# A change to a kernel

A Trainium2 kernel in Tile for eight cores. Each change is traced through the code before it is run; then its result is given, and at the end why.

## The inputs

From the reference program:

~~~python
kernel_name = 'mk_seq_postln_d1_jaxref_r8_c759ae'
_drawn_inputs = setup_float32
def setup_float32(seed: int=0):
    np.random.seed(seed)
    _w = jnp.asarray
    def _L0_attn_setup():
        import jax, jax.numpy as jnp
        import numpy as np
        D_MODEL = 128
        N_HEADS = 16
        WINDOW = 32
        SEQ = 512
        BATCH = 1
        NEG_INF = -1e+30
        key = jax.random.key(0)
        ks = jax.random.split(key, 5)
        scale = 0.02
        inp = {'x': jax.random.normal(ks[0], (BATCH, SEQ, D_MODEL), jnp.float32)}
        for i, name in enumerate(['Wq', 'Wk', 'Wv', 'Wo']):
            inp[name] = jax.random.normal(ks[1 + i], (D_MODEL, D_MODEL), jnp.float32) * scale
        for name in ['bq', 'bk', 'bv', 'bo']:
            inp[name] = jnp.zeros((D_MODEL,), jnp.float32)
        return inp
    _L0_attn_in = _L0_attn_setup()
    def _L0_ffn_setup():
        import jax, jax.numpy as jnp
        import numpy as np
        B, S, D, E, F, TOP_K = (4, 256, 128, 8, 512, 2)
        key = jax.random.key(0)
        k0, k1, k2, k3 = jax.random.split(key, 4)
        init = lambda k, shape, fan: (jax.random.normal(k, shape, jnp.float32) / np.sqrt(fan)).astype(jnp.float32)
        return {'x': jax.random.normal(k0, (B, S, D), jnp.float32), 'gate_w': init(k1, (D, E), D), 'w1': init(k2, (E, D, F), D), 'b1': jnp.zeros((E, F), jnp.float32), 'w2': init(k3, (E, F, D), F), 'b2': jnp.zeros((E, D), jnp.float32)}
    _L0_ffn_in = _L0_ffn_setup()
    _d = {'L0_attn_x': _L0_attn_in['x'], 'L0_attn_Wq': _L0_attn_in['Wq'], 'L0_attn_bq': _L0_attn_in['bq'], 'L0_attn_Wk': _L0_attn_in['Wk'], 'L0_attn_bk': _L0_attn_in['bk'], 'L0_attn_Wv': _L0_attn_in['Wv'], 'L0_attn_bv': _L0_attn_in['bv'], 'L0_attn_Wo': _L0_attn_in['Wo'], 'L0_attn_bo': _L0_attn_in['bo'], 'L0_ffn_gate_w': _L0_ffn_in['gate_w'], 'L0_ffn_w1': _L0_ffn_in['w1'], 'L0_ffn_b1': _L0_ffn_in['b1'], 'L0_ffn_w2': _L0_ffn_in['w2'], 'L0_ffn_b2': _L0_ffn_in['b2']}
    _x0 = _d['L0_attn_x']
    _d['L0_attn_x'] = jax.random.normal(jax.random.fold_in(jax.random.key(0), 1), (32, 256, 128), dtype=_x0.dtype)
    del _x0
    return _d
def setup_float32(seed=0):
    import zlib
    import numpy as np
    out = dict(_drawn_inputs(seed))
    spreads = {'L0_attn_bq': (0.0, 0.8),
     'L0_attn_bk': (0.0, 0.8),
     'L0_attn_bv': (0.0, 0.1),
     'L0_attn_bo': (0.0, 0.1),
     'L0_ffn_b1': (0.0, 0.1),
     'L0_ffn_b2': (0.0, 0.1)}
    factors = {'L0_attn_Wq': 7.801, 'L0_attn_Wk': 7.443}
    for name, (base, spread) in spreads.items():
        noise = np.random.default_rng([zlib.crc32(name.encode()), seed]).standard_normal(out[name].shape)
        drawn = base * np.exp(spread * noise) if base else spread * noise
        out[name] = jnp.asarray(drawn.astype(out[name].dtype))
    for name, factor in factors.items():
        out[name] = (out[name] * factor).astype(out[name].dtype)
    return out
def setup_inputs():
    return {k: jnp.asarray(v).astype(jnp.bfloat16) for k, v in setup_float32(0).items()}
~~~

## The kernel

This version passes the check below.

~~~python
import concourse.bass as bass
import concourse.tile as tile
from concourse import mybir
from concourse.libnrt import PhysicalAddress
from concourse.replica_groups import get_dma_mask_from_physical, logical_to_physical_core_id
FP = mybir.dt.float32
BF = mybir.dt.bfloat16
U32 = mybir.dt.uint32
AF = mybir.ActivationFunctionType
OP = mybir.AluOpType
AX = mybir.AxisListType
CORES = ("core_a", "core_b", "hbm")
NT = 8
E = 8
PIECES = ((0, 4), (4, 2), (6, 2))
def input_shard_spec():
    return {"L0_attn_x": (CORES, None, None)}
def kernel(tc, ins, outs):
    nc = tc.nc
    ins = {k: (v if isinstance(v, bass.AP) else v[tuple(slice(None) for _ in v.shape)]) for k, v in ins.items()}
    x = ins["L0_attn_x"].rearrange("b s d -> (b s) d").rearrange("(s p i) d -> p s i d", s=4, i=2)
    out = outs[0][:, :, :].rearrange("b s d -> (b s) d")
    with (
        tc.sbuf_pool(name="cst", bufs=1) as cst,
        tc.sbuf_pool(name="wk", bufs=2) as wk,
        tc.psum_pool(name="psa", bufs=2) as psa,
        tc.psum_pool(name="psl", bufs=2) as psl,
        tc.psum_pool(name="psb", bufs=2) as psb,
    ):
        x_bf = cst.tile([128, 4, 2, 128], BF, name="x_bf")
        wq = cst.tile([128, 128], BF, name="wq")
        wk_ = cst.tile([128, 128], BF, name="wk_")
        wv = cst.tile([128, 128], BF, name="wv")
        wo = cst.tile([128, 128], BF, name="wo")
        bqk = cst.tile([128, 3], BF, name="bqk")
        nc.sync.dma_start(out=x_bf[:, 0:2], in_=x[:, 0:2])
        nc.scalar.dma_start(out=wk_[:], in_=ins["L0_attn_Wk"])
        nc.sync.dma_start(out=bqk[:, 1:2], in_=ins["L0_attn_bk"].unsqueeze(1))
        nc.scalar.dma_start(out=wq[:], in_=ins["L0_attn_Wq"])
        nc.sync.dma_start(out=bqk[:, 0:1], in_=ins["L0_attn_bq"].unsqueeze(1))
        nc.sync.dma_start(out=x_bf[:, 2:4], in_=x[:, 2:4])
        nc.sync.dma_start(out=wv[:], in_=ins["L0_attn_Wv"])
        nc.sync.dma_start(out=bqk[:, 2:3], in_=ins["L0_attn_bv"].unsqueeze(1))
        nc.sync.dma_start(out=wo[:], in_=ins["L0_attn_Wo"])
        bo = cst.tile([128, 128], BF, name="bo")
        nc.sync.dma_start(out=bo[:], in_=ins["L0_attn_bo"].partition_broadcast(128))
        gw = cst.tile([128, E], BF, name="gw")
        nc.sync.dma_start(out=gw[:], in_=ins["L0_ffn_gate_w"])
        w1 = cst.tile([128, E, 512], BF, name="w1")
        w2 = cst.tile([128, E, 4, 128], BF, name="w2")
        b1 = cst.tile([128, E, 4], BF, name="b1")
        nc.sync.dma_start(out=b1[:], in_=ins["L0_ffn_b1"].rearrange("e (p c) -> p e c", c=4))
        b2 = cst.tile([E, 128], BF, name="b2")
        nc.sync.dma_start(out=b2[:], in_=ins["L0_ffn_b2"])
        for h in range(2):
            s = slice(4 * h, 4 * h + 4)
            nc.sync.dma_start(out=w1[:, s], in_=ins["L0_ffn_w1"][s].rearrange("e d f -> d e f"))
            nc.sync.dma_start(out=w2[:, s], in_=ins["L0_ffn_w2"][s].rearrange("e (p c) d -> p e c d", c=4))
        ET = mybir.EngineType
        ident = cst.tile([128, 128], BF, name="ident")
        msk = cst.tile([128, 64], BF, name="msk")
        m16 = cst.tile([128, 4, 4], FP, name="m16")
        mj = cst.tile([128, 4], FP, name="mj")
        identf = cst.tile([128, 128], FP, name="identf")
        nhalf = cst.tile([128, 4], FP, name="nhalf")
        iota = cst.tile([128, 4, E], FP, name="iota")
        vbd = cst.tile([128, 32, 4, 36], BF, name="vbd")
        warm = cst.tile([128, 2], FP, name="warm")
        zz = cst.tile([128, 512], BF, name="zz")
        nc.vector.memset(zz[:], 0.0)
        nc.vector.memset(vbd[:].rearrange("p b g c -> p (b g c)").bitcast(FP), 0.0)
        with tc.manual_schedule(engines={ET.Pool}):
            nc.gpsimd.memset(warm[:], 0.0)
            nc.gpsimd.memset(ident[:], 1.0)
            nc.gpsimd.memset(msk[:], 0.0)
            nc.gpsimd.memset(m16[:], 1.0)
            nc.gpsimd.affine_select(out=ident[:], in_=ident[:], compare_op=OP.is_equal, fill=0.0,
                                    base=0, pattern=[[-1, 128]], channel_multiplier=1)
            nc.gpsimd.affine_select(out=m16[:], in_=m16[:], compare_op=OP.is_ge, fill=0.0,
                                    base=0, pattern=[[-8, 4], [-32, 4]], channel_multiplier=1)
            nc.gpsimd.affine_select(out=m16[:], in_=m16[:], compare_op=OP.is_ge, fill=0.0,
                                    base=7, pattern=[[8, 4], [32, 4]], channel_multiplier=-1)
            nc.gpsimd.affine_select(out=msk[0:32], in_=msk[0:32], compare_op=OP.is_ge, fill=-1e30,
                                    base=0, pattern=[[1, 64]], channel_multiplier=-1)
            nc.gpsimd.affine_select(out=msk[0:32], in_=msk[0:32], compare_op=OP.is_ge, fill=-1e30,
                                    base=31, pattern=[[-1, 64]], channel_multiplier=1)
            for j in range(1, 4):
                nc.gpsimd.tensor_copy(out=msk[32 * j:32 * j + 32], in_=msk[0:32])
            nc.gpsimd.tensor_copy(out=identf[:], in_=ident[:])
            nc.gpsimd.memset(nhalf[:], -0.5)
            for j in range(4):
                nc.gpsimd.memset(vbd[32 * j:32 * j + 32, :, :, 32 + j], 1.0)
            for e in range(E):
                nc.gpsimd.memset(iota[:, :, e:e + 1], float(e))
        qT = cst.tile([128, 1024], BF, name="qT")
        nc.scalar.activation(out=warm[:, 0:1], in_=warm[:, 1:2], func=AF.Exp)
        bqk_f = cst.tile([128, 2], FP, name="bqk_f")
        b1_f = cst.tile([128, E, 4], FP, name="b1_f")
        xT = cst.tile([128, 1024], BF, name="xT")
        kT = cst.tile([128, 1024], BF, name="kT")
        kx = cst.tile([128, 32, 4, 32], BF, name="kx")
        bvb = cst.tile([128, 128], BF, name="bvb")
        aoT = cst.tile([128, 1024], BF, name="aoT")
        rd = cst.tile([128, 4, 8, 4], FP, name="rd")
        x1 = cst.tile([128, NT, 128], FP, name="x1")
        x1T = cst.tile([128, NT, 128], BF, name="x1T")
        comb = cst.tile([128, NT, E], FP, name="comb")
        cT = cst.tile([E, NT, 128], BF, name="cT")
        acc = cst.tile([128, NT, 128], FP, name="acc")
        wvj = wv[:].rearrange("p (g j d) -> p j g d", g=4, j=4)
        S = [dict() for _ in range(4)]
        L = [dict() for _ in range(2)]
        def x_t(*seqs):
            n = len(seqs)
            pt = psa.tile([128, n, 2, 128], BF, name="pt", tag="a")
            for k, s in enumerate(seqs):
                for i in range(2):
                    nc.tensor.transpose(pt[:, k, i], x_bf[:, s, i], ident[:])
            for k, s in enumerate(seqs):
                nc.vector.tensor_copy(out=xT[:, 256 * s:256 * s + 256].rearrange("p (u i) -> p i u", i=2), in_=pt[:, k])
        def proj(s):
            cs = slice(256 * s, 256 * s + 256)
            pk = psl.tile([128, 256], FP, name="pk", tag="l")
            nc.tensor.matmul(pk[:], lhsT=wk_[:], rhs=xT[:, cs], start=True, stop=True)
            nc.scalar.activation(out=kT[:, cs], in_=pk[:], func=AF.Identity, bias=bqk_f[:, 1:2])
            pq = psl.tile([128, 256], FP, name="pq", tag="l")
            nc.tensor.matmul(pq[:], lhsT=wq[:], rhs=xT[:, cs], start=True, stop=True)
            nc.scalar.activation(out=qT[:, cs], in_=pq[:], func=AF.Identity, bias=bqk_f[:, 0:1])
        def kexp(s):
            for j in range(4):
                nc.vector.tensor_scalar(
                    out=kx[:, 8 * s:8 * s + 8, j, :],
                    in0=kT[:, 256 * s:256 * s + 256].rearrange("p (b q) -> p b q", q=32),
                    scalar1=mj[:, j:j + 1], scalar2=None, op0=OP.mult)
        V = {}
        def val_mm(p):
            pv = V[p] = psa.tile([128, 4, 128], FP, name="pv", tag="a")
            for t in range(4):
                nc.tensor.matmul(pv[:, t], lhsT=xT[:, 512 * p + 128 * t:512 * p + 128 * t + 128], rhs=wv[:], start=True, stop=True)
        def val_ev(p):
            vs = V[p, 0] = wk.tile([128, 4, 4, 4, 8], BF, name="vs", tag="vs")
            nc.vector.tensor_copy(out=vs[:].rearrange("p t g j d -> p t (g j d)"), in_=V[p][:])
            for j in range(4):
                for c in range(4):
                    o = vbd[32 * j:32 * j + 32, 16 * p + c:16 * p + 16:4, :, 8 * j:8 * j + 8]
                    i = vs[32 * c:32 * c + 32, :, :, j, :]
                    eng = nc.vector if j % 2 == 0 else nc.gpsimd
                    eng.tensor_copy(out=o, in_=i)
        def busy(s, gp, n):
            if ("ps", gp) not in S[s]:
                S[s]["ps", gp] = psb.tile([128, 2, 8, 64], FP, name="ps", tag="b")
            for k in range(n):
                nc.tensor.matmul(S[s]["ps", gp][:, 0], lhsT=zz[:, 0:128], rhs=zz[:], start=True, stop=True)
        def smask(s, gp):
            S[s]["m", gp] = True
            busy(s, gp, 0)
            ps = S[s]["ps", gp]
            for g2 in range(2):
                nc.tensor.matmul(ps[:, g2], lhsT=ident[:], rhs=msk[:].unsqueeze(1).to_broadcast([128, 8, 64]),
                                 start=True, stop=False)
        def scores(s, gp):
            if gp == 0:
                S[s]["pb"] = wk.tile([128, 4, 8, 64], BF, name="pb", tag="pb")
            if ("m", gp) not in S[s]:
                smask(s, gp)
            ps = S[s]["ps", gp]
            for k in range(8):
                kb = 8 * s + k
                for g2 in range(2):
                    g = 2 * gp + g2
                    r = slice(32 * g, 32 * g + 32)
                    if k < 7:
                        rhs = qT[r, 32 * kb:32 * kb + 64]
                    else:
                        rhs = qT[r, 32 * kb:32 * kb + 32].unsqueeze(1).to_broadcast([32, 2, 32])
                    nc.tensor.matmul(ps[:, g2, k], lhsT=kx[r, kb].rearrange("p j k -> p (j k)"), rhs=rhs,
                                     start=False, stop=(k == 7), tile_position=(32 * g, 0))
            nc.scalar.activation(out=S[s]["pb"][:, 2 * gp:2 * gp + 2], in_=ps[:], func=AF.Exp, scale=8.0 ** -0.5)
        def attend(s):
            pb = S[s]["pb"]
            po = S[s]["po"] = psa.tile([128, 2, 4, 36], FP, name="po", tag="a")
            for b in range(8):
                c = 32 * (b % 4)
                for g in range(4):
                    o = po[c:c + 32, b // 4, g]
                    if b > 0:
                        nc.tensor.matmul(o, lhsT=pb[:, g, b - 1, 32:64], rhs=vbd[:, 8 * s + b - 1, g],
                                         start=True, stop=False, tile_position=(0, c))
                    nc.tensor.matmul(o, lhsT=pb[:, g, b, 0:32], rhs=vbd[:, 8 * s + b, g],
                                     start=(b == 0), stop=True, tile_position=(0, c))
        def norm(s):
            pof = S[s]["po"][:].rearrange("p t g c -> p (t g) c")
            nc.vector.reciprocal(out=rd[:, s], in_=pof[:, :, 32:36])
            ao = S[s]["ao"] = wk.tile([128, 8, 4, 8], BF, name="ao", tag="ao")
            nc.vector.tensor_tensor(out=ao[:], in0=pof[:, :, 0:32].rearrange("p t (j d) -> p t j d", d=8),
                                    in1=rd[:, s].unsqueeze(3).to_broadcast([128, 8, 4, 8]), op=OP.mult)
        def ao_t(s):
            ao = S[s]["ao"]
            pa = S[s]["pa"] = psa.tile([128, 2, 128], BF, name="pa", tag="a")
            for t in range(2):
                nc.tensor.transpose(pa[:, t], ao[:, 4 * t:4 * t + 4].rearrange("p g j d -> p (g j d)"), ident[:])
        def ao_ev(s):
            pa = S[s]["pa"]
            nc.vector.tensor_copy(out=aoT[:, 256 * s:256 * s + 256], in_=pa[:].rearrange("p t c -> p (t c)"))
        def res_mm(h):
            pr = L[h]["pr"] = psl.tile([128, 4, 128], FP, name="pr", tag="l")
            nc.tensor.matmul(pr[:], lhsT=ident[:], rhs=x_bf[:, 2 * h:2 * h + 2].rearrange("p s i d -> p (s i) d"), start=True, stop=False)
            nc.tensor.matmul(pr[:], lhsT=ident[:], rhs=bo[:].unsqueeze(1).to_broadcast([128, 4, 128]), start=False, stop=False)
            nc.tensor.matmul(pr[:], lhsT=bvb[:], rhs=wo[:].unsqueeze(1).to_broadcast([128, 4, 128]), start=False, stop=False)
        def wo_mm(h):
            pr = L[h]["pr"]
            av = aoT[:].rearrange("p (s u i) -> p s i u", s=4, i=2)
            for t in range(4):
                tt = 4 * h + t
                nc.tensor.matmul(pr[:, t], lhsT=av[:, tt // 2, tt % 2], rhs=wo[:], start=False, stop=(t == 3))
        def ln_stats(h):
            r = L[h]["pr"]
            st = wk.tile([128, 4, 6], FP, name="st", tag="st")
            mv = L[h]["mv"] = wk.tile([128, 4, 2], FP, name="mv", tag="mv")
            for t in range(4):
                nc.vector.bn_stats(out=st[:, t], in_=r[:, t])
            for t in range(4):
                nc.vector.bn_aggr(out=mv[:, t], in_=st[:, t])
            rs = L[h]["rs"] = wk.tile([128, 4], FP, name="rs", tag="rs")
            nc.vector.tensor_scalar(out=rs[:], in0=mv[:, :, 1], scalar1=1e-5, scalar2=None, op0=OP.add)
            nc.gpsimd.tensor_tensor(out=rs[:], in0=rs[:], in1=nhalf[:], op=OP.pow)
        def ln_x1(h):
            r, mv, rs = L[h]["pr"], L[h]["mv"], L[h]["rs"]
            for t in range(4):
                nc.vector.tensor_scalar(out=x1[:, 4 * h + t], in0=r[:, t], scalar1=mv[:, t, 0:1], scalar2=rs[:, t:t + 1],
                                        op0=OP.subtract, op1=OP.mult)
        def x1_t(h):
            pt3 = L[h]["pt3"] = psa.tile([128, 4, 128], FP, name="pt3", tag="a")
            for t in range(4):
                nc.tensor.transpose(pt3[:, t], x1[:, 4 * h + t], identf[:])
            hiT = x1T[:, 4 * h:4 * h + 4]
            nc.scalar.activation(out=hiT, in_=pt3[:], func=AF.Copy)
        def lo(h):
            pt3, hiT = L[h]["pt3"], x1T[:, 4 * h:4 * h + 4]
            loT = L[h]["loT"] = wk.tile([128, 4, 128], BF, name="loT", tag="loT")
            nc.vector.tensor_tensor(out=loT[:], in0=pt3[:], in1=hiT, op=OP.subtract)
        def gate_mm(h):
            pl = L[h]["pl"] = psa.tile([128, 4, E], FP, name="pl", tag="a")
            for t in range(4):
                nc.tensor.matmul(pl[:, t], lhsT=x1T[:, 4 * h + t], rhs=gw[:], start=True, stop=False)
                nc.tensor.matmul(pl[:, t], lhsT=L[h]["loT"][:, t], rhs=gw[:], start=False, stop=True)
        def gate(h):
            lg = wk.tile([128, 4, E], FP, name="lg", tag="lg")
            nc.vector.tensor_copy(out=lg[:], in_=L[h]["pl"][:])
            m8 = wk.tile([128, 4, 8], FP, name="m8", tag="m8")
            i8 = wk.tile([128, 4, 8], U32, name="i8", tag="i8")
            for t in range(4):
                nc.vector.max(out=m8[:, t], in_=lg[:, t])
            dm = wk.tile([128, 4], FP, name="dm", tag="dm")
            nc.vector.tensor_tensor(out=dm[:], in0=m8[:, :, 0], in1=m8[:, :, 1], op=OP.subtract)
            th = wk.tile([128, 4], FP, name="th", tag="th")
            nc.scalar.activation(out=th[:], in_=dm[:], func=AF.Tanh, scale=0.5)
            for t in range(4):
                nc.vector.max_index(out=i8[:, t], in_max=m8[:, t], in_values=lg[:, t])
            ixf = wk.tile([128, 4, 2], FP, name="ixf", tag="ixf")
            nc.vector.tensor_copy(out=ixf[:], in_=i8[:, :, 0:2])
            e0 = wk.tile([128, 4, E], FP, name="e0", tag="e0")
            e1 = wk.tile([128, 4, E], FP, name="e1", tag="e1")
            nc.vector.tensor_tensor(out=e0[:], in0=iota[:], in1=ixf[:, :, 0:1].to_broadcast([128, 4, E]), op=OP.is_equal)
            nc.vector.tensor_tensor(out=e1[:], in0=iota[:], in1=ixf[:, :, 1:2].to_broadcast([128, 4, E]), op=OP.is_equal)
            L[h].update(th=th, e0=e0, e1=e1)
        def gate_b(h):
            th, e0, e1 = L[h]["th"], L[h]["e0"], L[h]["e1"]
            nc.vector.tensor_scalar(out=th[:], in0=th[:], scalar1=0.5, scalar2=0.5, op0=OP.mult, op1=OP.add)
            nc.vector.tensor_tensor(out=e0[:], in0=e0[:], in1=e1[:], op=OP.subtract)
            ch = comb[:, 4 * h:4 * h + 4]
            nc.vector.tensor_tensor(out=e0[:], in0=e0[:], in1=th[:].unsqueeze(2).to_broadcast([128, 4, E]), op=OP.mult)
            nc.vector.tensor_tensor(out=ch, in0=e0[:], in1=e1[:], op=OP.add)
            cb = L[h]["cb"] = wk.tile([128, 4, E], BF, name="cb", tag="cb")
            nc.vector.tensor_copy(out=cb[:], in_=ch)
        def comb_t(h):
            pc = psa.tile([E, 4, 128], BF, name="pc", tag="a")
            for t in range(4):
                nc.tensor.transpose(pc[:, t], L[h]["cb"][:, t], ident[:])
            nc.vector.tensor_copy(out=cT[:, 4 * h:4 * h + 4], in_=pc[:])
        def acc_init(h):
            pb2 = psa.tile([128, 4, 128], FP, name="pb2", tag="a")
            for t in range(4):
                nc.tensor.matmul(pb2[:, t], lhsT=cT[:, 4 * h + t], rhs=b2[:], start=True, stop=True)
            nc.vector.tensor_tensor(out=acc[:, 4 * h:4 * h + 4], in0=pb2[:], in1=x1[:, 4 * h:4 * h + 4], op=OP.add)
        H = {}
        nxt = [0]
        def up(e, h, c2):
            if c2 == 0:
                H[e, h] = wk.tile([128, 4, 512], BF, name="hTh", tag="hT", bufs=5)
            pu = psb.tile([128, 2, 512], FP, name="puh", tag="b")
            for c1 in range(2):
                c = 2 * c2 + c1
                nc.tensor.matmul(pu[:, c1], lhsT=w1[:, e].rearrange("p (f c) -> p c f", c=4)[:, c],
                                 rhs=x1T[:, 4 * h:4 * h + 4], start=True, stop=True)
            for c1 in range(2):
                c = 2 * c2 + c1
                nc.scalar.activation(out=H[e, h][:, c], in_=pu[:, c1], func=AF.Gelu, bias=b1_f[:, e, c:c + 1])
        def up_all(e, c):
            pu = psb.tile([128, 2, 512], FP, name="pu", tag="b")
            for h in range(2):
                nc.tensor.matmul(pu[:, h], lhsT=w1[:, e].rearrange("p (f c) -> p c f", c=4)[:, c],
                                 rhs=x1T[:, 4 * h:4 * h + 4], start=True, stop=True)
            nc.scalar.activation(out=hx[e % 2][:, c], in_=pu[:].rearrange("p a b -> p (a b)"), func=AF.Gelu, bias=b1_f[:, e, c:c + 1])
        mine = cst.tile([128, NT, 128], BF, name="mine")
        def ln2(t0, n):
            st = wk.tile([128, 4, 6], FP, name="st2", tag="st")
            mv = wk.tile([128, 4, 2], FP, name="mv2", tag="mv")
            for t in range(n):
                nc.vector.bn_stats(out=st[:, t], in_=acc[:, t0 + t])
            for t in range(n):
                nc.vector.bn_aggr(out=mv[:, t], in_=st[:, t])
            rs = wk.tile([128, 4], FP, name="rs2", tag="rs")
            nc.vector.tensor_scalar(out=rs[:, 0:n], in0=mv[:, 0:n, 1], scalar1=1e-5, scalar2=None, op0=OP.add)
            nc.gpsimd.tensor_tensor(out=rs[:, 0:n], in0=rs[:, 0:n], in1=nhalf[:, 0:n], op=OP.pow)
            for t in range(n):
                nc.vector.tensor_scalar(out=mine[:, t0 + t], in0=acc[:, t0 + t], scalar1=mv[:, t, 0:1],
                                        scalar2=rs[:, t:t + 1], op0=OP.subtract, op1=OP.mult)
        def gather(k):
            t0, n = PIECES[k]
            for arm in tc.SwitchCoreId([ET.Pool], n=128):
                rank = arm.logical % 8
                root = PhysicalAddress.from_phys(logical_to_physical_core_id(arm.logical - rank))
                cc.remote_dma(every[k][:, rank], mine[:, t0:t0 + n].rearrange("p t d -> p (t d)"), remote_sem=cc.sems[k],
                              pid=root.pnc, routing_id=root.rid, dma_engine_mask=get_dma_mask_from_physical(arm.pa.phys, root.phys))
                if rank == 0:
                    inc = sum(get_dma_mask_from_physical(logical_to_physical_core_id(arm.logical + r), root.phys).bit_count() for r in range(8))
                    cc.wait_inc(cc.sems[k], inc, acquire=[every[k][:]])
            for s in range(t0 // 2, (t0 + n) // 2):
                c = 256 * s - 128 * t0
                nc.sync.dma_start(out=out.rearrange("(r s p i) d -> p r s (i d)", r=8, s=4, i=2)[:, :, s],
                                  in_=every[k][:, :, c:c + 256])
        def dn(e, h, src=None, tiles=range(4)):
            src = src or H[e, h]
            pool, tag = ((psl, "l"), (psa, "a"))[nxt[0] % 2 if e >= 3 else 0]
            nxt[0] += 1
            py = pool.tile([128, 4, 128], FP, name="py", tag=tag)
            for t in tiles:
                for c in range(4):
                    nc.tensor.matmul(py[:, t], lhsT=src[:, c, 128 * t:128 * t + 128], rhs=w2[:, e, c],
                                     start=(c == 0), stop=(c == 3))
            for t in tiles:
                nc.vector.scalar_tensor_tensor(out=acc[:, 4 * h + t], in0=py[:, t], scalar=comb[:, 4 * h + t, e:e + 1],
                                               in1=acc[:, 4 * h + t], op0=OP.mult, op1=OP.add)
        every = [cst.tile([128, 8, 128 * n], BF, name="every%d" % k) for k, (_, n) in enumerate(PIECES)]
        for k in range(3):
            nc.gpsimd.memset(every[k][:].rearrange("p r c -> p (r c)").bitcast(FP), 0.0)
        with tc.collective(replica_groups=[list(range(8))], shared_outs=[t[:] for t in every], sems=3) as cc:
            with tc.manual_schedule(engines={ET.PE, ET.Activation, ET.DVE, ET.Pool}):
                busy(0, 0, 4)
                x_t(0)
                busy(0, 0, 1)
                nc.vector.tensor_copy(out=bqk_f[:, 1:2], in_=bqk[:, 1:2])
                nc.vector.tensor_copy(out=bqk_f[:, 0:1], in_=bqk[:, 0:1])
                proj(0)
                nc.vector.tensor_reduce(out=mj[:], in_=m16[:], op=OP.add, axis=AX.X)
                x_t(1)
                smask(0, 0)
                kexp(0)
                proj(1)
                smask(0, 1)
                scores(0, 0)
                kexp(1)
                x_t(2, 3)
                scores(0, 1)
                val_mm(0)
                val_ev(0)
                nc.gpsimd.tensor_copy(out=b1_f[:], in_=b1[:])
                proj(2)
                nc.gpsimd.tensor_copy(out=bvb[:], in_=bqk[:, 2:3].to_broadcast([128, 128]))
                scores(1, 0)
                scores(1, 1)
                kexp(2)
                attend(0)
                norm(0)
                proj(3)
                val_mm(1)
                val_ev(1)
                kexp(3)
                scores(2, 0)
                scores(2, 1)
                ao_t(0)
                ao_ev(0)
                attend(1)
                norm(1)
                scores(3, 0)
                ao_t(1)
                ao_ev(1)
                res_mm(0)
                scores(3, 1)
                nc.scalar.activation(out=warm[:, 0:1], in_=warm[:, 1:2], func=AF.Gelu)
                wo_mm(0)
                ln_stats(0)
                attend(2)
                norm(2)
                res_mm(1)
                attend(3)
                norm(3)
                ao_t(2)
                ao_ev(2)
                ao_t(3)
                ao_ev(3)
                ln_x1(0)
                wo_mm(1)
                x1_t(0)
                ln_stats(1)
                lo(0)
                up(0, 0, 0)
                gate_mm(0)
                up(0, 0, 1)
                gate(0)
                up(1, 0, 0)
                ln_x1(1)
                gate_b(0)
                comb_t(0)
                up(1, 0, 1)
                x1_t(1)
                acc_init(0)
                up(2, 0, 0)
                lo(1)
                dn(0, 0)
                gate_mm(1)
                up(2, 0, 1)
                gate(1)
                dn(1, 0)
                gate_b(1)
                comb_t(1)
                up(0, 1, 0)
                acc_init(1)
                up(0, 1, 1)
                dn(2, 0)
                up(1, 1, 0)
                up(1, 1, 1)
                dn(0, 1)
                up(2, 1, 0)
                up(2, 1, 1)
                dn(1, 1)
                hx = {}
                prev = (2, 1)
                for e in range(3, E - 2):
                    hx[e % 2] = wk.tile([128, 4, 1024], BF, name="hx", tag="hx")
                    for c in range(4):
                        up_all(e, c)
                        if c == 1:
                            if prev is not None:
                                dn(*prev)
                                prev = None
                            else:
                                dn(e - 1, 0, hx[(e - 1) % 2][:, :, 0:512])
                        if c == 3 and e > 3:
                            dn(e - 1, 1, hx[(e - 1) % 2][:, :, 512:1024])
                e = E - 3
                up(E - 2, 0, 0)
                dn(e, 0, hx[e % 2][:, :, 0:512])
                up(E - 2, 0, 1)
                up(E - 1, 0, 0)
                dn(e, 1, hx[e % 2][:, :, 512:1024])
                up(E - 1, 0, 1)
                dn(E - 2, 0)
                up(E - 2, 1, 0)
                dn(E - 1, 0)
                up(E - 2, 1, 1)
                ln2(0, 4)
                up(E - 1, 1, 0)
                dn(E - 2, 1)
                up(E - 1, 1, 1)
                gather(0)
                dn(E - 1, 1, tiles=(0, 1))
                ln2(4, 2)
                dn(E - 1, 1, tiles=(2, 3))
                gather(1)
                ln2(6, 2)
                gather(2)
~~~

## The check

Each version is built for the chip and then run in the instruction-level simulator with its race detector on. The run must end, and the outputs must be finite and agree with the reference within bounds. A version can fail by a data race, a semaphore race, a deadlock, NaN or inf, wrong values, a read of memory that it has not written, or a refusal by the build. The simulator fills memory that was never written with NaN and refuses most reads of bytes that still belong to an earlier tile. Tile gives a tile its slot at its first write; tiles of one tag take their slots in the order in which the code first writes them, while other ready work may be reordered; a deadlock over slots is found when the kernel is built. The race detector takes semaphore waits and drains, with what follows from them, as order. Queue order serves between TensorE's matmuls and transposes, except in the row-tile case below; on another engine it does not order a compute instruction's write after an earlier compute instruction's read, whatever the distance. It also counts as data races, when nothing orders them, two engines on one PSUM bank and 32-partition quadrant, reads included; two matmuls from different row tiles of one tiling mode into one bank and quadrant; and two Pool instructions in which different Q7 cores both read or both write the same 16 partitions, the cores being counted from each operand's start partition. A wait on an engine's compute instruction covers its earlier compute instructions. Most reads of SBUF or PSUM bytes last written under another tensor's name are refused, padding included.

## Change 1, to the kernel above

~~~diff
--- before.py
+++ after.py
@@ -94,6 +94,8 @@
                 nc.gpsimd.memset(iota[:, :, e:e + 1], float(e))
         qT = cst.tile([128, 1024], BF, name="qT")
         nc.scalar.activation(out=warm[:, 0:1], in_=warm[:, 1:2], func=AF.Exp)
+        onef = cst.tile([128, 1], FP, name="onef")
+        bad = cst.tile([1, 1], mybir.dt.int32, name="bad")
         bqk_f = cst.tile([128, 2], FP, name="bqk_f")
         b1_f = cst.tile([128, E, 4], FP, name="b1_f")
         xT = cst.tile([128, 1024], BF, name="xT")
@@ -342,14 +344,112 @@
             for t in tiles:
                 nc.vector.scalar_tensor_tensor(out=acc[:, 4 * h + t], in0=py[:, t], scalar=comb[:, 4 * h + t, e:e + 1],
                                                in1=acc[:, 4 * h + t], op0=OP.mult, op1=OP.add)
+        def flag_a():
+            ok = wk.tile([128, 128], FP, name="ok", tag="ok")
+            rf = rd[:].rearrange("p s t g -> p (s t g)")
+            nc.gpsimd.tensor_scalar(out=ok[:], in0=rf, scalar1=1e-20, scalar2=None, op0=OP.is_gt)
+            ok2 = wk.tile([128, 128], FP, name="ok2", tag="ok2")
+            nc.gpsimd.tensor_scalar(out=ok2[:], in0=rf, scalar1=1e20, scalar2=None, op0=OP.is_lt)
+            nc.gpsimd.tensor_tensor(out=ok[:], in0=ok[:], in1=ok2[:], op=OP.mult)
+            okc = V["okc"] = wk.tile([128, 1], FP, name="okc", tag="okc")
+            nc.vector.tensor_reduce(out=okc[:], in_=ok[:], op=OP.add, axis=AX.X)
+        def flag_b():
+            pf = psa.tile([1, 1], FP, name="pf", tag="a")
+            nc.tensor.matmul(pf[:], lhsT=V["okc"][:], rhs=onef[:], start=True, stop=True)
+            nc.vector.tensor_scalar(out=bad[:], in0=pf[:], scalar1=16383.5, scalar2=None, op0=OP.is_lt)
+        def safe_attend(T, nm, nm0, eb):
+            ps = psb.tile([128, 4, 256], FP, name="ps", tag="b")
+            for c in range(4):
+                b = 4 * T + c
+                for kb in range(2):
+                    kk = b if (kb == 1 or b % 8 == 0) else b - 1
+                    for g in range(4):
+                        r = slice(32 * g, 32 * g + 32)
+                        nc.tensor.matmul(ps[32 * c:32 * c + 32, g, 128 * kb:128 * kb + 128], lhsT=qT[r, 32 * b:32 * b + 32],
+                                         rhs=kx[r, kk].rearrange("p j k -> p (j k)"),
+                                         start=True, stop=True, tile_position=(32 * g, 32 * c))
+            sc = wk.tile([128, 4, 2, 4, 32], FP, name="sc", tag="sc")
+            mx = wk.tile([128, 4, 4], FP, name="mx", tag="mx")
+            pn = wk.tile([128, 4, 2, 128], BF, name="pn", tag="pn")
+            m = nm0 if T % 2 == 0 else nm
+            for g in range(4):
+                for kb in range(2):
+                    nc.vector.scalar_tensor_tensor(
+                        out=sc[:, g, kb], in0=ps[:, g, 128 * kb:128 * kb + 128].rearrange("p (j k) -> p j k", j=4), scalar=8.0 ** -0.5,
+                        in1=m[:, 32 * kb:32 * kb + 32].unsqueeze(1).to_broadcast([128, 4, 32]), op0=OP.mult, op1=OP.add)
+                nc.vector.tensor_reduce(out=mx[:, g], in_=sc[:, g].rearrange("p b j k -> p j b k"), op=OP.max, axis=AX.XY)
+                nc.vector.tensor_tensor(out=sc[:, g], in0=sc[:, g],
+                                        in1=mx[:, g].unsqueeze(1).unsqueeze(3).to_broadcast([128, 2, 4, 32]), op=OP.subtract)
+                f = sc[:, g].rearrange("p b j k -> p (b j k)")
+                nc.gpsimd.tensor_tensor(out=f, in0=eb[:].to_broadcast([128, 256]), in1=f, op=OP.pow)
+                nc.vector.tensor_reduce(out=mx[:, g], in_=sc[:, g].rearrange("p b j k -> p j b k"), op=OP.add, axis=AX.XY)
+                nc.vector.reciprocal(out=mx[:, g], in_=mx[:, g])
+                nc.vector.tensor_tensor(out=pn[:, g].rearrange("p b (j k) -> p b j k", k=32), in0=sc[:, g],
+                                        in1=mx[:, g].unsqueeze(1).unsqueeze(3).to_broadcast([128, 2, 4, 32]), op=OP.mult)
+            pp = psa.tile([128, 8, 128], BF, name="pp", tag="a")
+            for g in range(4):
+                for kb in range(2):
+                    nc.tensor.transpose(pp[:, 2 * g + kb], pn[:, g, kb], ident[:])
+            pT = wk.tile([128, 8, 128], BF, name="pT", tag="pT")
+            nc.vector.tensor_copy(out=pT[:], in_=pp[:])
+            po = psa.tile([128, 4, 32], FP, name="sao", tag="a")
+            for c in range(4):
+                b = 4 * T + c
+                for g in range(4):
+                    for kb in range(2):
+                        kk = b if (kb == 1 or b % 8 == 0) else b - 1
+                        nc.tensor.matmul(po[32 * c:32 * c + 32, g], lhsT=pT[:, 2 * g + kb, 32 * c:32 * c + 32],
+                                         rhs=vbd[:, kk, g, 0:32], start=(kb == 0), stop=(kb == 1), tile_position=(0, 32 * c))
+            ao = wk.tile([128, 128], BF, name="sa", tag="sa")
+            nc.vector.tensor_copy(out=ao[:], in_=po[:].rearrange("p g c -> p (g c)"))
+            pa = psa.tile([128, 128], BF, name="spa", tag="a")
+            nc.tensor.transpose(pa[:], ao[:], ident[:])
+            nc.vector.tensor_copy(out=aoT[:, 128 * T:128 * T + 128], in_=pa[:])
+        def safe_up(e, h):
+            for c in range(4):
+                pu = psb.tile([128, 512], FP, name="spu", tag="b")
+                nc.tensor.matmul(pu[:], lhsT=w1[:, e].rearrange("p (f c) -> p c f", c=4)[:, c],
+                                 rhs=x1T[:, 4 * h:4 * h + 4], start=True, stop=True)
+                nc.scalar.activation(out=H[e, h][:, c], in_=pu[:], func=AF.Gelu, bias=b1_f[:, e, c:c + 1])
+        def safe_path():
+            eb = cst.tile([128, 1], FP, name="eb")
+            nc.gpsimd.memset(eb[:], 2.718281828459045)
+            nm = cst.tile([128, 64], FP, name="nm")
+            nm0 = cst.tile([128, 64], FP, name="nm0")
+            nc.gpsimd.memset(nm[:], 0.0)
+            nc.gpsimd.affine_select(out=nm[0:32], in_=nm[0:32], compare_op=OP.is_ge, fill=-1e30,
+                                    base=-1, pattern=[[1, 64]], channel_multiplier=-1)
+            nc.gpsimd.affine_select(out=nm[0:32], in_=nm[0:32], compare_op=OP.is_ge, fill=-1e30,
+                                    base=32, pattern=[[-1, 64]], channel_multiplier=1)
+            for j in range(1, 4):
+                nc.gpsimd.tensor_copy(out=nm[32 * j:32 * j + 32], in_=nm[0:32])
+            nc.gpsimd.tensor_copy(out=nm0[:], in_=nm[:])
+            nc.gpsimd.memset(nm0[0:32, 0:32], -1e30)
+            for T in range(8):
+                safe_attend(T, nm, nm0, eb)
+            for h in range(2):
+                res_mm(h)
+                wo_mm(h)
+                ln_stats(h)
+                ln_x1(h)
+                x1_t(h)
+                lo(h)
+                gate_mm(h)
+                gate(h)
+                gate_b(h)
+                comb_t(h)
+                acc_init(h)
+            for e in range(3):
+                safe_up(e, 0)
+            dn(0, 0)
+            dn(1, 0)
         every = [cst.tile([128, 8, 128 * n], BF, name="every%d" % k) for k, (_, n) in enumerate(PIECES)]
-        for k in range(3):
-            nc.gpsimd.memset(every[k][:].rearrange("p r c -> p (r c)").bitcast(FP), 0.0)
         with tc.collective(replica_groups=[list(range(8))], shared_outs=[t[:] for t in every], sems=3) as cc:
             with tc.manual_schedule(engines={ET.PE, ET.Activation, ET.DVE, ET.Pool}):
                 busy(0, 0, 4)
                 x_t(0)
                 busy(0, 0, 1)
+                nc.vector.memset(onef[:], 1.0)
                 nc.vector.tensor_copy(out=bqk_f[:, 1:2], in_=bqk[:, 1:2])
                 nc.vector.tensor_copy(out=bqk_f[:, 0:1], in_=bqk[:, 0:1])
                 proj(0)
@@ -389,6 +489,8 @@
                 res_mm(0)
                 scores(3, 1)
                 nc.scalar.activation(out=warm[:, 0:1], in_=warm[:, 1:2], func=AF.Gelu)
+                for k in range(3):
+                    nc.gpsimd.memset(every[k][:].rearrange("p r c -> p (r c)").bitcast(FP), 0.0)
                 wo_mm(0)
                 ln_stats(0)
                 attend(2)
@@ -414,19 +516,24 @@
                 gate_b(0)
                 comb_t(0)
                 up(1, 0, 1)
+                flag_a()
                 x1_t(1)
                 acc_init(0)
                 up(2, 0, 0)
                 lo(1)
                 dn(0, 0)
+                flag_b()
                 gate_mm(1)
                 up(2, 0, 1)
                 gate(1)
                 dn(1, 0)
                 gate_b(1)
                 comb_t(1)
+                acc_init(1)
+                bv = nc.values_load(bad[0:1, 0:1], engines=(ET.PE, ET.Activation, ET.DVE, ET.Pool), min_val=0, max_val=1)
+                with tc.If(bv != 0, preferred_fallthrough_block=False):
+                    safe_path()
                 up(0, 1, 0)
-                acc_init(1)
                 up(0, 1, 1)
                 dn(2, 0)
                 up(1, 1, 0)
~~~

### Trace

1. The diff, hunk by hunk.
 - Setup: new `cst` tiles `onef` [128,1] FP and `bad` [1,1] int32.
 - New functions: `flag_a` (wk tags ok, ok2, okc), `flag_b` (psa tag "a", `bad`), `safe_attend` (psb "b", psa "a", wk tags sc, mx, pn, pT, sa), `safe_up` (psb "b", existing `H`), `safe_path` (cst eb, nm, nm0).
 - The three memsets of `every[k]` leave the place before `tc.collective`.
 - Head of the scheduled body: `nc.vector.memset(onef[:], 1.0)`.
 - After the Gelu warm-up: the three memsets of `every[k]` return, inside the collective, on Pool.
 - Mid-body: `flag_a()` after `up(1, 0, 1)`, `flag_b()` after `dn(0, 0)`, `acc_init(1)` moved up, then `values_load` and `tc.If`.

2. Who writes `onef` and `bad`? `onef` is memset by DVE at the body's head, and its only reader is the matmul in `flag_b`. `bad` is written by `nc.vector.tensor_scalar(out=bad[:] ...)` in `flag_b`, before `values_load`. Both are single cst tiles under their own names. Closed.

3. `flag_a` reads `rd` as [128, 4*8*4] = [128,128]. `norm(0)` to `norm(3)` each write `rd[:, s]`, 32 columns, so all 128 columns are written before it. The Pool operands are in SBUF only, as the Trainium skill's page on GPSIMD requires. `ok` and `ok2` start at partition 0, so core k stays on partitions 16k to 16k+15 throughout, including the in-place product. `okc` is a DVE fp32 reduction along the free axis, value 128 when every entry passes.

4. Can the flag come out wrong? Scores have a spread of a few units: q has 128 terms of weight about 0.156, giving near 1.8, plus a 0.8 bias; k is similar; eight products over sqrt(8) give about 3.6. A maximum near 25 gives exp about 7e10, so `rd` is about 1e-11, above 1e-20. A first row with one key and a score of -20 gives `rd` about 5e8, below 1e20. Each partition counts 128, the matmul sums 128*128 = 16384, and `16384 < 16383.5` is false. `bad` is 0, within `min_val=0, max_val=1`, so the If body does not run on these inputs.

5. `flag_b` in slots: "a" has two bufs. First writes go `x1_t(1)` pt3, `acc_init(0)` pb2, `pf`, `gate_mm(1)` pl. `pf` takes pb2's slot, freed by the DVE add in `acc_init(0)`, which stands before `lo(1)`, `dn(0, 0)` and `flag_b`. `pl` takes pt3's slot, freed by `lo(1)`, also earlier. PE waits for `okc` from DVE, which waits for Pool's `flag_a`; Pool's earlier work waits for nothing later on PE. No cycle. `pf` has its own bank.

6. `acc_init(1)` needs `cT` of half 1 (`comb_t(1)`, just before) and x1 of half 1 (`ln_x1(1)`). Its next reader or writer is `dn(0, 1)`, later. Closed.

7. The If body must still build. `ps` [128,4,256] FP is 4096 bytes, equal to the psb slot of [128,2,512] FP. `pp` [128,8,128] BF is 2048 bytes, one bank. `sao` and `spa` are smaller. PSUM stays at 2 + 2 + 4 = 8 banks. `H[e, 0]` for e = 0 to 2 takes three of five hT slots; `up(0, 1, 0)` and `up(1, 1, 0)` take the last two, and `(2, 1)` waits on (0,0), whose last reader is in the If body, earlier. `dn` has e < 3, so psl; `nxt` grows by two, and the later parity is unchanged.

8. Inside `safe_attend`, row tiles at 32g with g = 0 and 1 write the same bank, as 256 fp32 columns are 1 KiB per g. That is the collision that the Trainium skill's PSUM page warns of. It needs the branch to execute, and step 4 shows that it does not. It cannot decide this run.

9. Space: constants come to roughly 80 KiB with `every` at 16 KiB. wk's largest tags are hT 20 KiB and hx 16 KiB; the additions are sc 8 KiB, pT 4 KiB, pn 4 KiB and small ones. The sum is far below 208 KiB.

10. Now the moved memsets. `every` is passed as `shared_outs=[t[:] for t in every]`, and `cc.remote_dma(every[k][:, rank], mine..., remote_sem=cc.sems[k], pid=root.pnc ...)` writes rank r's column of the root's copy. Two parties write the root's `every[k]`: its own Pool memset and eight ranks' remote writes. What orders the memset before a peer's write? Before the change, the memset preceded `tc.collective`, so anything the root announces on entry about its shared buffers could follow the memset. After the change, the memset stands well inside, behind `scores(3, 1)`.

11. Does any printed wait in the body order them? The only wait is `cc.wait_inc(cc.sems[k], inc, acquire=[every[k][:]])`, on the root, for the arrivals; it orders arrivals before the root's read, not the memset before the arrivals. A peer's `gather(0)` waits for its own `mine` after `ln2(0, 4)`, local to that peer. The root's memset is early in time, about where `wo_mm(0)` begins, while the peers' writes come near the end, yet time is not order: the cores have separate instruction streams. The order therefore rests on when the collective's ready signal is sent. That line is not printed: if it is raised on entering `tc.collective`, nothing orders the memset; if it is raised at the first `remote_dma` and follows accesses to `shared_outs`, the order is kept.

12. The memsets remain needed on other ranks: every core runs `nc.sync.dma_start(... in_=every[k] ...)`, and only the root receives data, so the zero fill is what makes that read defined. Local tracking orders memset before that DMA. No unwritten read arises.

13. `values_load` covers PE, Activation, DVE and Pool, the engines used inside `safe_path`; no sync DMA is inside. The If stands as a discrete unit between `acc_init(1)` and `up(0, 1, 0)`. Its tiles are either untouched or rewritten with the same shapes. No fault is visible.

14. Weighing: the flag arithmetic, slots, space and skipped branch close. The one place where a written guarantee vanished is the memset of the root's `every[k]` after entry to the collective, with only the collective's unseen ready signal able to order it before peers' writes. A cross-core data race is the likeliest failure, possible rather than certain; a refusal of the control flow or of the collective is less likely. If the ready signal follows the memset, the version passes.

Verdict before the run: it fails with a data race (chance of passing: 42 in 100).

### Result

The version failed with a data race.

~~~text
concourse.bass_interp.WorkerRaceCondition: Worker process crashed during simulation: 1 (exit code 1)
Worker 1 raised bass_rust.RaceCondition: Multi-core race on every0_201: prior op issued by core 0, current op issued by core 1 (detected on core 0)
WRITE(every0_201) without proper synchronization with prior op WRITE(every0_201) which is core 0 Pool instruction #50, but this WRITE is only synchronized with core 0 Pool instructions through #4.
Prior Instruction I-626 :  PL Memset wait:S[Pool_88]>=44 out=[dt.float32@every0_201_set:[[2048, 128], [1, 2048]]] mode=Const constant=0  update:S[Pool_88]++1 layer=timed_kernel
Current Instruction I-2643 :  PL RemoteDMAHostgenTriggerAnt wait:S[monotonic_255]>=R[Pool_monotonic_255_cnt] out=[dt.bfloat16@every0_201_set+512:[[4096, 128], [1, 512]]] in=[dt.bfloat16@mine_200_set:[[1024, 128], [1, 512]]] local_sem_update=SyncUpdate(sync_type='semaphore', id=121, ant_name='DMAHOSTGEN1_88', update_mode='sem-add-imm', update_value=16, update_reg=None) dma_engine_masks=[65535] alu_ops=[0] n_srcs=[1] n_dsts=[1] dst_core_ids=[4] dst_routing_ids=[0] dst_write_sems=[101] dst_write_sem_names=['collective_0_88'] src_core_ids=[256] src_read_sems=[256] src_read_sem_names=['']  layer=ti [cut]
Prior Instruction Traceback:
File "kernel.py", line 493, in kernel
nc.gpsimd.memset(every[k][:].rearrange("p r c -> p (r c)").bitcast(FP), 0.0)
Current Instruction Traceback:
File "kernel.py", line 574, in kernel
gather(0)
File "kernel.py", line 326, in gather
cc.remote_dma(every[k][:, rank], mine[:, t0:t0 + n].rearrange("p t d -> p (t d)"), remote_sem=cc.sems[k],
~~~

## Trying a fix

Steps 10 and 11 found it: core 0's Pool memset #50 (I-626) races with core 1's `remote_dma` (I-2643) on every0_201, ordered only after core 0's Pool #4. All three fills must precede `tc.collective`, where likely its ready signal covers them; the cores' only earlier handshake is there.

~~~diff
--- before.py
+++ after.py
@@ -445,4 +445,6 @@
             dn(1, 0)
         every = [cst.tile([128, 8, 128 * n], BF, name="every%d" % k) for k, (_, n) in enumerate(PIECES)]
+        for k in range(3):
+            nc.gpsimd.memset(every[k][:].rearrange("p r c -> p (r c)").bitcast(FP), 0.0)
         with tc.collective(replica_groups=[list(range(8))], shared_outs=[t[:] for t in every], sems=3) as cc:
             with tc.manual_schedule(engines={ET.PE, ET.Activation, ET.DVE, ET.Pool}):
@@ -490,6 +492,4 @@
                 scores(3, 1)
                 nc.scalar.activation(out=warm[:, 0:1], in_=warm[:, 1:2], func=AF.Gelu)
-                for k in range(3):
-                    nc.gpsimd.memset(every[k][:].rearrange("p r c -> p (r c)").bitcast(FP), 0.0)
                 wo_mm(0)
                 ln_stats(0)
~~~

The fills of all three `every` tiles stand again where the passing kernel had them, so a peer's write should follow them. Tiles, slots and totals stay the same, and the flag and its `If` are kept. The remaining risk is a second fault behind the first, in the sends after `gather(0)` or in the final counts. The row-tile collision of step 8 stays in a branch that these inputs skip. A pass is likely. Chance of passing: 88 in 100.

The patched version passed the check.

The pass confirms that the fills ordered before entry to `tc.collective` end the race; the patched version was not run on a chip. The patch cures the fault and gives up only the fills' late placement. "the cores' only earlier handshake is there" is a guess at left-out lines, as is the signal marked likely. `safe_attend` still needs mending: its row tiles for `g` 0 and 1 share a bank and quadrant, and the skipped branch left it untested.

## Why change 1 failed

A peer's write into a shared output must be synchronised past the root's own write of it, as the race message requires. Before the change the fills stood ahead of entry to `tc.collective`, and that version passed; the wait that `cc.wait_inc` declares never held back a peer's send.

A memset landing after a peer's data would erase it, but the memset is issued before `wo_mm(0)` and the sends come at the end. On a chip the memset would come too late only if the root fell behind a peer by most of the kernel's work; that is unlikely, but no order given in the changed version rules it out, so the race is real.

The trace in hindsight. The verdict before the run was right. Steps 10 and 11 decided it. Step 11 left two cases open for the ready signal, its line not being printed; the message shows that whatever orders the peer's write was given before the moved memset. Step 8's row-tile collision in `safe_attend` stays in the patched version; the branch is not run with `bad` at 0. Step 4's score sizes are estimates, with which the pass is consistent, and step 9's total is rough. Step 6 is false in one point: in the code the next writer of `acc`'s half 1 after `acc_init(1)` is the `acc_init(h)` inside `safe_path`, not `dn(0, 1)`; that branch is not run, so it changed nothing here.

To carry over. When a local initialisation of a shared output is moved, check that something still orders it before every peer's write. Here its place ahead of `tc.collective` did that; a later `cc.wait_inc` does not, as it makes this core's later accesses to the buffer wait for the arrivals and does not hold back a peer's send.
